# A change to a kernel

A Trainium2 kernel in Tile for eight cores. Each change is traced through the code before it is run; then its result is given, and at the end why.

## The inputs

From the reference program:

~~~python
kernel_name = 'mk_perceiver_d1_seqx_r2_02f293'
~~~

The reference program's inputs, by name, type and shape, before any split over the cores:

~~~text
x: bfloat16 [16, 64, 512]
ctx_768: bfloat16 [16, 512, 384]
L0_xattn_Wq: bfloat16 [512, 512]
L0_xattn_Wk: bfloat16 [384, 512]
L0_xattn_Wv: bfloat16 [384, 512]
L0_xattn_Wo: bfloat16 [512, 512]
L0_xattn_bo: bfloat16 [512]
L0_attn_Wq: bfloat16 [512, 512]
L0_attn_Wk: bfloat16 [512, 512]
L0_attn_Wv: bfloat16 [512, 512]
L0_attn_Wf: bfloat16 [16, 512]
L0_attn_Wg1: bfloat16 [32, 512]
L0_attn_Wg2: bfloat16 [512, 32]
L0_attn_ln_w: bfloat16 [512]
L0_attn_Wo: bfloat16 [512, 512]
L0_ffn_gate_w: bfloat16 [512, 8]
L0_ffn_w1: bfloat16 [8, 512, 2048]
L0_ffn_b1: bfloat16 [8, 2048]
L0_ffn_w2: bfloat16 [8, 2048, 512]
L0_ffn_b2: bfloat16 [8, 512]
~~~

## The kernel

This version passes the check below. Parts that the changes do not touch are left out, as marked.

~~~python
import numpy as np
import ml_dtypes
from concourse import bass, libnrt, mybir
from concourse import replica_groups as RG
from concourse.expressions import smin
BF = mybir.dt.bfloat16
F32 = mybir.dt.float32
I32 = mybir.dt.int32
U32 = mybir.dt.uint32
F16 = mybir.dt.float16
AF = mybir.ActivationFunctionType
OP = mybir.AluOpType
AX = mybir.AxisListType
ET = mybir.EngineType
CORES = ("core_a", "core_b", "hbm")
C0 = 320
PIECES = ((0, 2), (2, 3), (3, 4))
WMAX = 384
YW = 1216
def input_shard_spec():
    return {
        "x": (CORES, None, None),
        "ctx_768": (CORES, None, None),
        "L0_ffn_w1": (CORES, None, None),
        "L0_ffn_w2": (CORES, None, None),
        "L0_ffn_b1": (CORES, None),
        "L0_attn_Wq": (CORES, None),
        "L0_attn_Wk": (CORES, None),
        "L0_attn_Wv": (CORES, None),
        "L0_attn_Wo": (CORES, None),
    }
def _consts():
    idx = np.arange(128)
    ustrict = (idx[:, None] < idx[None, :]).astype(np.float32)
    e64 = np.zeros((128, 64), np.float32)
    e64[idx, idx % 64] = 1.0
    e0 = e64.copy()
    e0[:, 0] = 0.0
    packed = np.concatenate([ustrict, np.ones((128, 128), np.float32), e64, e0], axis=1)
    return packed.astype(ml_dtypes.bfloat16)
def kernel(tc, ins, outs):
    nc = tc.nc
    V, S, G, PE, SY = nc.vector, nc.scalar, nc.gpsimd, nc.tensor, nc.sync
# ... lines 44 to 46 left out
    with ctx:
        cp = ctx.enter_context(tc.sbuf_pool(name="persist", bufs=1))
        wk = ctx.enter_context(tc.sbuf_pool(name="work", bufs=2))
        order = ctx.enter_context(ExitStack())
        abctx = ExitStack()
        ab = abctx.enter_context(tc.sbuf_pool(name="ab", bufs=1))
        pk = _consts()
        cst_d = nc.inline_tensor(pk, name="cst")
        iota_d = nc.inline_tensor(np.tile(np.arange(1, 1025, dtype=np.float16), (128, 1)), name="iotac")
        io8_d = nc.inline_tensor(np.tile(np.arange(8, dtype=np.uint32), (128, 1)), name="iota8")
        cst = cp.tile([128, pk.shape[1]], BF, name="cst")
        idt = cp.tile([128, 128], BF, name="idt")
        id_d = nc.inline_tensor(np.eye(128, dtype=np.float32).astype(ml_dtypes.bfloat16), name="identc")
        ident = idt[:, :]
        ustr = cst[:, 0:128]
        ones = cst[:, 128:256]
        e64 = cst[:, 256:320]
        e0 = cst[:, 320:384]
        iota = cp.tile([128, 1024], F16, name="iota")
        io8 = cp.tile([128, 8], U32, name="io8")
        NG = 1024 + 64
        gwall = ab.tile([128, 8, NG], BF, name="gwall")
        xall = [cp.tile([128, 8, 256], BF, name=f"xall{i}") for i in range(2)]
        mall = cp.tile([128, 8, 16], BF, name="mall")
        PW = [128 * (p[1] - p[0]) for p in PIECES]
        NP = len(PIECES)
        yall = [cp.tile([128, 8, w], BF, name=f"yall{i}") for i, w in enumerate(PW)]
        fall = [cp.tile([128, 8, 256], BF, name=f"fall{i}") for i in range(2)]
        cc = ctx.enter_context(tc.collective(
            replica_groups=[list(range(8))], sems=4 + 2 * NP,
            shared_outs=[gwall[:], mall[:]] + [t[:] for t in xall + yall + fall]))
        ctxn = ab.tile([128, 8, 384], BF, name="ctxn")
        wkt = ab.tile([128, 3, 512], BF, name="wkt")
        wvt = ab.tile([128, 3, 512], BF, name="wvt")
        wqt = ab.tile([128, 4, 512], BF, name="wqt")
        wot = ab.tile([128, 4, 512], BF, name="wot")
        bot = ab.tile([1, 512], BF, name="bot")
        xb = cp.tile([128, 512], BF, name="xb")
        gwn = [ab.tile([128, 512], BF, name=f"gwn{i}") for i in range(2)]
        wfg = ab.tile([48, 512], BF, name="wfg")
        wg2 = ab.tile([128, 4, 32], BF, name="wg2")
        lnb = ab.tile([128, 512], BF, name="lnb")
        gatew = cp.tile([128, 4, 8], BF, name="gatew")
        gater = cp.tile([128, 8], BF, name="gater")
        b1n = cp.tile([16, 128], BF, name="b1n")
        b2n = cp.tile([8, 512], BF, name="b2n")
        w1 = cp.tile([128, 4, 2048], BF, name="w1")
        w2 = cp.tile([128, 16, 512], BF, name="w2")
        yT = cp.tile([128, 4, YW], BF, name="yT")
        hi = slice(64, 128)
        cin = ins["ctx_768"]
        SY.dma_start(out=idt[:], in_=id_d[:, :])
        S.dma_start(out=ctxn[:, 0:4, :], in_=cin[0].rearrange("(p n) d -> p n d", n=4))
        SY.dma_start(out=wkt[:], in_=ins["L0_xattn_Wk"].rearrange("(k p) f -> p k f", p=128))
        S.dma_start(out=ctxn[:, 4:8, :], in_=cin[1].rearrange("(p n) d -> p n d", n=4))
# ... lines 102 to 111 left out
        pid = nc.sync.partition_id()
# ... lines 113 to 122 left out
        nhalf = cp.tile([128, 8], F32, name="nhalf")
        G.memset(nhalf[:], -0.5)
        zer = cp.tile([128, 128], BF, name="zer")
# ... lines 126 to 128 left out
        def rsqrt(o, var, eps, op=OP.add):
            n = var.shape[-1]
            ve = wk.tile([128, 8], F32, name="ve", bufs=4)
            V.tensor_scalar(out=ve[:, 0:n], in0=var, scalar1=eps, scalar2=None, op0=op)
            G.tensor_tensor(out=o, in0=ve[:, 0:n], in1=nhalf[:, 0:n], op=OP.pow)
        def stats(src, eps, nm):
            st = wk.tile([128, 6], F32, name="st" + nm)
            mv = wk.tile([128, 2], F32, name="mv" + nm)
            rs = wk.tile([128, 1], F32, name="rs" + nm)
            V.bn_stats(out=st[:], in_=src)
            V.bn_aggr(out=mv[:], in_=st[:])
            rsqrt(rs[:], mv[:, 1:2], eps)
            return mv, rs
        def tp(dst_ps, src, k):
            PE.transpose(dst_ps, src, ident[0:k, 0:k])
        x2 = cp.tile([128, 512], F32, name="x2")
        x3 = cp.tile([128, 512], F32, name="x3")
        wfgT = ab.tile([128, 4, 48], BF, name="wfgT")
        wg2T = ab.tile([32, 512], BF, name="wg2T")
        b1T = cp.tile([128, 16], F32, name="b1T")
        gwmine = ab.tile([128, NG], BF, name="gwmine")
        gwc = cp.tile([128, 4, 8], F32, name="gwc")
        gch = cp.tile([128, 4, 8], BF, name="gch")
        gcl = cp.tile([128, 4, 8], BF, name="gcl")
# ... lines 153 to 155 left out
        def ptile(shape, dt=F32, name="mm"):
            return ps.tile(shape, dt, name=name, tag="mm", bufs=6)
        def ttile(shape, name="pt", dt=BF):
            return ps.tile(shape, dt, name=name, tag="pt", bufs=2)
        def transpose4(src, ncol=4, c0=0):
            pt = ttile([128, ncol, 128])
            for k in range(ncol):
                tp(pt[:, k, :], src[:, c0 + 128 * k:c0 + 128 * k + 128], 128)
            return pt
        def warm(n):
            wrm = ptile([128, 512])
            for _ in range(n):
                PE.matmul(wrm[:], zer[:, :], zmov, start=True, stop=True)
        ctxT = ab.tile([128, 3, 1024], BF, name="ctxT")
        kT = ab.tile([128, 4, 2, 512], BF, name="kT")
        vv = ab.tile([128, 8, 512], BF, name="vv")
        xn = ab.tile([128, 512], BF, name="xn")
        xnT = ab.tile([128, 4, 128], BF, name="xnT")
        DC, AC = V.tensor_copy, S.copy
        def ctx_t(b, d, ev):
            pt = ttile([128, 4, 128])
            for n in range(4):
                tp(pt[:, n, :], ctxn[:, 4 * b + n, 128 * d:128 * d + 128], 128)
            ev(ctxT[:, d, 512 * b:512 * b + 512], pt[:].rearrange("p a b -> p (a b)"))
        def kmm(pk_, m, b, d):
            PE.matmul(pk_[:], wkt[:, d, 128 * m:128 * m + 128], ctxT[:, d, 512 * b:512 * b + 512], start=d == 0, stop=d == 2)
        def vproj(n, ev):
            pv = ptile([128, 512])
            for d in range(3):
                PE.matmul(pv[:], ctxT[:, d, 128 * n:128 * n + 128], wvt[:, d, :], start=d == 0, stop=d == 2)
            ev(vv[:, n, :], pv[:])
        warm(9)
        G.tensor_tensor(out=gwn[1][hi, :], in0=gwn[1][hi, :], in1=lnb[hi, :], op=OP.mult)
# ... lines 189 to 201 left out
        mv1, rs1 = stats(xb[:], 1e-5, "1")
        def k1(m, ev):
            pk_ = ptile([128, 512])
            for d in range(3):
                kmm(pk_, m, 1, d)
            ev(kT[:, m, 1, :], pk_[:])
        k1(0, AC)
        k1(1, DC)
        V.tensor_scalar(out=xn[:], in0=xb[:], scalar1=mv1[:, 0:1], scalar2=rs1[:], op0=OP.subtract, op1=OP.mult)
        k1(2, AC)
        pt = transpose4(xn)
        DC(xnT[:], pt[:])
        k1(3, AC)
        qT = ab.tile([128, 4, 128], BF, name="qT")
# ... lines 216 to 219 left out
        V.tensor_scalar(out=qT[:], in0=pq[:], scalar1=0.125, scalar2=None, op0=OP.mult)
        cm = ab.tile([128, 4], F32, name="cm")
        cmb = ab.tile([128, 4], BF, name="cmb")
        jk = ab.tile([128, 512], BF, name="jk")
# ... lines 224 to 228 left out
        rsum = ab.tile([128, 8], F32, name="rsum")
        rrec = ab.tile([128, 8], F32, name="rrec")
        attnT = ab.tile([128, 8, 4, 128], BF, name="attnT")
        ats = {}
        def score(g):
            sps = [ptile([128, 512]) for _ in range(2)]
            for b0 in range(2):
                for u in range(2):
                    b = b0 ^ u
                    p0 = 64 * u
                    PE.matmul(sps[u][64 * b:64 * b + 64, :], qT[p0:p0 + 64, g, 64 * b:64 * b + 64], kT[p0:p0 + 64, g, b, :], start=True, stop=True)
            for u in range(2):
                h = 2 * g + u
                nm = wk.tile([128, 1], F32, name="nm", bufs=4)
                V.tensor_reduce(out=nm[:], in_=sps[u][:], axis=AX.X, op=OP.max, negate=True)
                at = wk.tile([128, 512], BF, name="at", bufs=4)
                S.activation(out=at[:], in_=sps[u][:], func=AF.Exp, bias=nm[:], scale=1.0, accum_out=rsum[:, h:h + 1])
                ats[h] = at
        def attn_t(h, ev):
            pt = transpose4(ats[h])
            ev(attnT[:, h, :, :], pt[:])
        score(0)
        pgm = ptile([128, 8])
        for k in range(4):
            PE.matmul(pgm[:], ones, gatew[:, k, :], start=k == 0, stop=k == 3)
        gmean = cp.tile([128, 8], F32, name="gmean")
        grc = cp.tile([128, 8], F32, name="grc")
        grh = cp.tile([128, 2, 8], BF, name="grh")
        V.tensor_scalar(out=gmean[:], in0=pgm[:], scalar1=1.0 / 512, scalar2=None, op0=OP.mult)
        G.tensor_tensor(out=grc[hi, :], in0=gater[hi, :], in1=gmean[hi, :], op=OP.subtract)
        G.tensor_copy(grh[hi, 0, :], grc[hi, :])
        G.tensor_tensor(out=grh[hi, 1, :], in0=grc[hi, :], in1=grh[hi, 0, :], op=OP.subtract)
        for i in range(2):
            pt = ptile([128, 4, 128])
            for k in range(4):
                PE.matmul(pt[:, k, :], gwn[i][:, 128 * k:128 * k + 128], ident, start=True, stop=False)
                PE.matmul(pt[:, k, :], cmb[:, i:i + 1].to_broadcast([128, 128]), ident, start=False, stop=True)
            (DC, AC)[i](gwmine[:, 512 * i:512 * i + 512], pt[:].rearrange("p a b -> p (a b)"))
        vproj(2, AC)
        pwg = ptile([128, 4, 8])
        for k in range(4):
            for j in range(2):
                PE.matmul(pwg[:, k, :], gwn[1][hi, 128 * k:128 * k + 128], grh[hi, j, :], start=j == 0, stop=False)
                PE.matmul(pwg[:, k, :], cmb[hi, 1:2].to_broadcast([64, 128]), grh[hi, j, :], start=False, stop=j == 1)
        AC(gwmine[:, 1024:1056], pwg[:].rearrange("p a b -> p (a b)"))
        V.tensor_tensor(out=gwmine[:, 1056:1088], in0=pwg[:].rearrange("p a b -> p (a b)"), in1=gwmine[:, 1024:1056], op=OP.subtract)
        incg = cc.remote_dma_broadcast_einops(gwall[:], gwmine[:], remote_sem=cc.sems[0], repeat="R p f -> S p R f")
        V.tensor_copy(w1[0:1, 0, 0:1], gwmine[0:1, 1087:1088])
        V.tensor_copy(w2[0:1, 0, 0:1], gwmine[0:1, 1087:1088])
        SY.dma_start(out=w1[:], in_=ins["L0_ffn_w1"][0].rearrange("(k p) f -> p k f", p=128))
        SY.dma_start(out=w2[:], in_=ins["L0_ffn_w2"][0].rearrange("(k p) f -> p k f", p=128))
        for i in range(2):
            G.memset(fall[i][:, 1:8, :], 0.0)
        dht = ab.tile([128, 16, 64], BF, name="dht")
        G.tensor_copy(dht[:], e64.unsqueeze(1).to_broadcast([128, 16, 64]))
        G.tensor_tensor(out=gwc[:], in0=gatew[:], in1=gmean[:].unsqueeze(1).to_broadcast([128, 4, 8]), op=OP.subtract)
        G.tensor_copy(gch[:], gwc[:])
        G.tensor_tensor(out=gcl[:], in0=gwc[:], in1=gch[:], op=OP.subtract)
        gv = gwall[:, :, 0:1024].rearrange("p r (a k m o) -> p r a k m o", a=2, k=4, m=2)
        gwg = gwall[:, :, 1024:1088].rearrange("p r (j c) -> p c r j", j=2)
        score(1)
        attn_t(0, DC)
        vproj(3, AC)
        attn_t(1, DC)
        vproj(4, AC)
        score(2)
        attn_t(2, AC)
        vproj(5, DC)
        attn_t(3, DC)
        vproj(6, AC)
        vproj(7, AC)
        score(3)
        pt = ttile([128, 4, 48], dt=F32)
# ... lines 302 to 308 left out
        po = ptile([128, 8, 64])
        def av(h):
            for n in range(4):
                for b in range(2):
                    PE.matmul(po[64 * b:64 * b + 64, h, :], attnT[:, h, n, 64 * b:64 * b + 64], vv[:, 4 * b + n, 64 * h:64 * h + 64], start=n == 0, stop=n == 3)
        px = ptile([128, 512])
        pxt = ptile([128, 4, 128])
        on = ab.tile([128, 512], BF, name="on")
        oT = ab.tile([128, 4, 128], BF, name="oT")
        def on_half(u):
            c = slice(256 * u, 256 * u + 256)
            V.tensor_tensor(out=on[:, c].rearrange("p (h d) -> p h d", d=64), in0=po[:, 4 * u:4 * u + 4, :], in1=rrec[:, 4 * u:4 * u + 4].unsqueeze(2).to_broadcast([128, 4, 64]), op=OP.mult)
        def ot_half(u):
            pt = transpose4(on, 2, 256 * u)
            DC(oT[:, 2 * u:2 * u + 2, :], pt[:])
        def wo_half(u):
            for k in (2 * u, 2 * u + 1):
                PE.matmul(px[:], oT[:, k, :], wot[:, k, :], start=False, stop=k == 3)
            for m in range(4):
                c = slice(128 * m, 128 * m + 128)
                for k in (2 * u, 2 * u + 1):
                    PE.matmul(pxt[:, m, :], wot[:, k, c], oT[:, k, :], start=False, stop=m == 3 and k == 3)
# ... lines 331 to 342 left out
        junk = wk.tile([1, 1], F32, name="junk")
        S.activation(out=junk[:], in_=rsum[0:1, 7:8], func=AF.Silu)
# ... lines 345 to 357 left out
        x2T = ab.tile([128, 2, 4, 128], BF, name="x2T")
        st2 = wk.tile([128, 6], F32, name="st2")
        mv2 = wk.tile([128, 2], F32, name="mv2")
        rs2 = wk.tile([128, 1], F32, name="rs2")
        AC(x2T[:, 0], pxt[:])
        V.bn_stats(out=st2[:], in_=px[:])
        V.bn_aggr(out=mv2[:], in_=st2[:])
        rsqrt(rs2[:], mv2[:, 1:2], 1e-5)
        V.tensor_tensor(out=x2T[:, 1], in0=pxt[:], in1=x2T[:, 0], op=OP.subtract)
        AC(x2[:], px[:])
        cc.wait_inc(cc.sems[0], incg, acquire=[gwall[:]])
        xT = x2T[:, 0]
        rh2 = ab.tile([128, 1], F32, name="rh2")
        V.tensor_scalar(out=rh2[:], in0=rs2[:], scalar1=0.5, scalar2=None, op0=OP.mult)
        pz = ttile([128, 16], dt=F32)
        for k in range(4):
            PE.matmul(pz[:], xT[:, k, :], wfgT[:, k, 0:16], start=k == 0, stop=k == 3)
        def proj(a, i):
            pp = ptile([128, 8, 64])
            for k in range(4):
                PE.matmul(pp[:], xT[:, k, :], gv[:, :, a, k, i, :], start=k == 0, stop=k == 3)
            return pp[:].rearrange("p r o -> p (r o)")
        pk_, pq_ = proj(0, 1), proj(0, 0)
        sg = ab.tile([128, 16], F32, name="sg")
        sh = ab.tile([128, 16], BF, name="sh")
        sl = ab.tile([128, 16], BF, name="sl")
        kn = ab.tile([128, 512], BF, name="kn")
        qn = ab.tile([128, 512], BF, name="qn")
        S.activation(out=sg[:], in_=pz[:], func=AF.Tanh, scale=rh2[:])
        S.activation(out=kn[:], in_=pk_, func=AF.Silu, scale=rs2[:])
        V.tensor_scalar(out=sg[:], in0=sg[:], scalar1=0.5, scalar2=0.5, op0=OP.mult, op1=OP.add)
        DC(sh[:], sg[:])
        V.tensor_tensor(out=sl[:], in0=sg[:], in1=sh[:], op=OP.subtract)
        S.activation(out=qn[:], in_=pq_, func=AF.Silu, scale=rs2[:])
        pds = [ptile([128, 8, 64]) for _ in range(2)]
        def decay_mm(u):
            for h in range(8 * u, 8 * u + 8):
                for j, s_ in enumerate((sh, sl)):
                    for b in range(2):
                        r = slice(64 * b, 64 * b + 64)
                        PE.matmul(pds[u][r, h % 8, :], s_[r, h:h + 1].to_broadcast([64, 64]), e0[r, :], start=j == 0, stop=j == 1)
        decay_mm(0)
        kgT = ab.tile([128, 4, 128], BF, name="kgT")
        qgT = ab.tile([128, 4, 128], BF, name="qgT")
        k2 = ab.tile([128, 512], BF, name="k2")
        rk = ab.tile([128, 16], F32, name="rk")
# ... lines 404 to 409 left out
        pt = transpose4(kn)
        AC(kgT[:], pt[:])
        pt = transpose4(qn)
        AC(qgT[:], pt[:])
        decay_mm(1)
        dT = ab.tile([128, 16, 64], BF, name="dT")
        def scan(u):
            V.tensor_tensor_scan(out=dT[:, 8 * u:8 * u + 8, :].rearrange("p h t -> p (h t)"), data0=pds[u][:].rearrange("p h t -> p (h t)"),
                                 data1=dht[:, 8 * u:8 * u + 8, :].rearrange("p h t -> p (h t)"), initial=0.0, op0=OP.mult, op1=OP.add)
        scan(0)
        scan(1)
        an = ab.tile([128, 2, 4, 64], BF, name="an")
        am = ab.tile([128, 16, 64], BF, name="am")
# ... lines 423 to 434 left out
        vg = ab.tile([128, 512], BF, name="vg")
        S.activation(out=vg[:], in_=pv_, func=AF.Silu, scale=rs2[:])
        for j in (2, 3, 0, 1):
            V.tensor_tensor(out=amv[:, j], in0=an[:, j] if j < 2 else pas[j][:], in1=dTv[:, j], op=OP.mult)
        pg = ttile([32, 128], dt=F32)
        for k in range(4):
            PE.matmul(pg[:], wfgT[:, k, 16:48], xT[:, k, :], start=k == 0, stop=k == 3)
        g1T = ab.tile([32, 128], BF, name="g1T")
        AC(g1T[:], pg[:])
        pxl = ptile([128, 8])
        for j, (i, gc) in enumerate(((0, gch), (0, gcl), (1, gch))):
            for k in range(4):
                PE.matmul(pxl[:], x2T[:, i, k, :], gc[:, k, :], start=j == 0 and k == 0, stop=j == 2 and k == 3)
        lx = cp.tile([128, 8], F32, name="lx")
        pgg = ptile([128, 512])
        PE.matmul(pgg[:], g1T[:], wg2T[:], start=True, stop=True)
        tg = ab.tile([128, 512], BF, name="tg")
        S.activation(out=tg[:], in_=pgg[:], func=AF.Tanh, scale=rh2[:])
        AC(lx[:], pxl[:])
        wgs = ab.tile([128, 32], F32, name="wgs")
        wgh = ab.tile([128, 2, 32], BF, name="wgh")
        pt3 = ttile([128, 16])
        tp(pt3[:], b1n[:], 16)
        AC(b1T[:], pt3[:])
        vs = ab.tile([128, 16, 32], BF, name="vs")
        og = ab.tile([128, 512], BF, name="og")
        ogT = ab.tile([128, 4, 128], BF, name="ogT")
        pb = [ptile([128, 8, 32]) for _ in range(2)]
        for u in range(2):
            c = slice(8 * u, 8 * u + 8)
            V.tensor_tensor(out=vs[:, c, :], in0=vg[:, 256 * u:256 * u + 256].rearrange("p (h d) -> p h d", d=32), in1=rk[:, c].unsqueeze(2).to_broadcast([128, 8, 32]), op=OP.mult)
            for h in range(8):
                for b in range(2):
                    r = slice(64 * b, 64 * b + 64)
                    PE.matmul(pb[u][r, h, :], am[r, 8 * u + h, :], vs[r, 8 * u + h, :], start=True, stop=True)
        V.tensor_reduce(out=wgs[:], in_=gwg, axis=AX.XY, op=OP.add)
        for u in range(2):
            c = slice(256 * u, 256 * u + 256)
            V.scalar_tensor_tensor(out=og[:, c], in0=tg[:, c], scalar=1.0, in1=pb[u][:].rearrange("p h d -> p (h d)"), op0=OP.add, op1=OP.mult)
            pt = transpose4(og, 2, 256 * u)
            AC(ogT[:, 2 * u:2 * u + 2, :], pt[:])
        AC(wgh[:, 0, :], wgs[:])
        V.tensor_tensor(out=wgh[:, 1, :], in0=wgs[:], in1=wgh[:, 0, :], op=OP.subtract)
        S.activation(out=junk[:], in_=ogT[0:1, 3, 0:1], func=AF.Gelu)
        mv3, rs3 = stats(og[:], 4e-5, "3")
        pl = ptile([128, 8])
        for j in range(2):
            for k in range(4):
                PE.matmul(pl[:], ogT[:, k, :], wgh[:, j, 8 * k:8 * k + 8], start=j == 0 and k == 0, stop=j == 1 and k == 3)
        py = [ptile([128, 4, 64]) for _ in range(2)]
        for u in range(2):
            for k in range(4):
                PE.matmul(py[u][:], ogT[:, k, :], gv[:, 4 * u:4 * u + 4, 1, k, 1, :], start=k == 0, stop=k == 3)
        lg = cp.tile([128, 8], F32, name="lg")
        m8 = cp.tile([128, 8], F32, name="m8")
        i8 = cp.tile([128, 8], U32, name="i8")
        M12 = cp.tile([128, 2, 8], F32, name="M12")
        msend = cp.tile([128, 8, 16], BF, name="msend")
        V.scalar_tensor_tensor(out=lg[:], in0=pl[:], scalar=rs3[:], in1=lx[:], op0=OP.mult, op1=OP.add)
        V.max(out=m8[:], in_=lg[:])
        V.max_index(out=i8[:], in_max=m8[:], in_values=lg[:])
        V.tensor_tensor(out=M12[:], in0=io8[:].unsqueeze(1).to_broadcast([128, 2, 8]), in1=i8[:, 0:2].unsqueeze(2).to_broadcast([128, 2, 8]), op=OP.is_equal)
        V.tensor_tensor(out=msend[:], in0=M12[:, 0].unsqueeze(2).to_broadcast([128, 8, 16]), in1=M12[:, 1].unsqueeze(2).to_broadcast([128, 8, 16]), op=OP.add)
        inc1 = cc.remote_dma_broadcast_einops(mall[:], msend[:], remote_sem=cc.sems[1], rearrange="R p S f -> S p R f")
        st4 = wk.tile([128, 2, 6], F32, name="st4")
        mv4 = wk.tile([128, 2], F32, name="mv4")
        rs4 = wk.tile([128, 1], F32, name="rs4")
        for u in range(2):
            c = slice(256 * u, 256 * u + 256)
            V.scalar_tensor_tensor(out=x3[:, c], in0=py[u][:].rearrange("p r o -> p (r o)"), scalar=rs3[:], in1=x2[:, c], op0=OP.mult, op1=OP.add)
            V.bn_stats(out=st4[:, u, :], in_=x3[:, c])
        V.bn_aggr(out=mv4[:], in_=st4[:])
        rsqrt(rs4[:], mv4[:, 1:2], 1e-5)
        mine = cp.tile([128, 512], BF, name="mine")
        incx = []
        for i in range(2):
            c = slice(256 * i, 256 * i + 256)
            V.tensor_scalar(out=mine[:, c], in0=x3[:, c], scalar1=mv4[:, 0:1], scalar2=rs4[:], op0=OP.subtract, op1=OP.mult)
            incx.append(cc.remote_dma_broadcast_einops(xall[i][:], mine[:, c], remote_sem=cc.sems[2 + i], repeat="R p f -> S p R f"))
        warm(6)
        cc.wait_inc(cc.sems[1], inc1, acquire=[mall[:]])
        mr = mall[:, :, 0]
        mi = cp.tile([128, 8], BF, name="mi")
        V.tensor_tensor_scan(out=mi[:], data0=ones[:, 0:8], data1=mr, initial=0.0, op0=OP.mult, op1=OP.add)
        plr = ptile([128, 8])
        PE.matmul(plr[:], ustr, mr, start=True, stop=True)
        pof = ptile([128, 8])
        PE.matmul(pof[:], ones, mi[:], start=True, stop=True)
        ofi = cp.tile([1, 8], I32, name="ofi")
        wni = cp.tile([1, 7], I32, name="wni")
        V.tensor_scalar(out=wni[:], in0=pof[0:1, 0:7], scalar1=float(WMAX), scalar2=None, op0=OP.min)
        V.tensor_copy(ofi[:], pof[0:1, :])
        slr = cp.tile([128, 8], F32, name="slr")
        V.scalar_tensor_tensor(out=slr[:], in0=plr[:], scalar=1.0, in1=mr, op0=OP.add, op1=OP.mult)
        P = cp.tile([128, 8, 128], BF, name="P")
        for r in range(8):
            V.tensor_scalar(out=P[:, r, :], in0=iota[:, 0:128], scalar1=slr[:, r:r + 1], scalar2=None, op0=OP.is_equal)
        abctx.close()
        fp = ctx.enter_context(tc.sbuf_pool(name="ffnp", bufs=1))
        why = "counts of a 0/1 mask over 1024 tokens"
        pgx = [ptile([128, 512]) for d in range(4)]
        for d in range(4):
            PE.matmul(pgx[d][:], zer[:, :], zmov, start=True, stop=False)
        _, win = nc.values_load_multi_w_load_instructions(wni[0:1, 0:7], engines=[ET.PE], min_val=0, max_val=WMAX, skip_runtime_bounds_check_because=why, bass_reorder=False)
        cnt = nc.values_load(ofi[0:1, 7:8], min_val=0, max_val=1024, skip_runtime_bounds_check_because=why)
        for i in range(2):
            cc.wait_inc(cc.sems[2 + i], incx[i], acquire=[xall[i][:]])
        with tc.If(cnt > C0):
            mw = fp.tile([128, 8], BF, name="mw")
            sw = fp.tile([128, 8], F32, name="sw")
            Pw = fp.tile([128, 8, 128], BF, name="Pw")
            xw = fp.tile([128, 4, 128], BF, name="xw")
            hw = fp.tile([128, 16, 128], BF, name="hw")
            pg_ = ttile([128, 8], dt=F32)
            V.tensor_tensor(out=mw[:], in0=mi[:], in1=mr, op=OP.subtract)
            PE.matmul(pg_[:], ustr, mr, start=True, stop=False)
            PE.matmul(pg_[:], ones, mw[:], start=False, stop=True)
            V.scalar_tensor_tensor(out=sw[:], in0=pg_[:], scalar=1.0, in1=mr, op0=OP.add, op1=OP.mult)
            V.tensor_scalar(out=sw[:], in0=sw[:], scalar1=-float(C0), scalar2=None, op0=OP.add)
            with tc.For_i(C0, cnt, 128) as c0:
                for r in range(8):
                    V.tensor_scalar(out=Pw[:, r, :], in0=iota[:, 0:128], scalar1=sw[:, r:r + 1], scalar2=None, op0=OP.is_equal)
                V.tensor_scalar(out=sw[:], in0=sw[:], scalar1=-128.0, scalar2=None, op0=OP.add)
                px_ = ttile([128, 4, 128], dt=F32)
                for d in range(4):
                    for r in range(8):
                        PE.matmul(px_[:, d, :], xall[d // 2][:, r, 128 * (d % 2):128 * (d % 2) + 128], Pw[:, r, :], start=r == 0, stop=r == 7)
                V.tensor_copy(xw[:], px_[:])
                for f in range(16):
                    ph = ttile([128, 128], dt=F32)
                    for d in range(4):
                        PE.matmul(ph[:], w1[:, d, 128 * f:128 * f + 128], xw[:, d, :], start=d == 0, stop=d == 3)
                    S.activation(out=hw[:, f, :], in_=ph[:], func=AF.Gelu, bias=b1T[:, f:f + 1], scale=1.0)
                py_ = ttile([128, 4, 128], dt=F32)
                for d in range(4):
                    for f in range(16):
                        PE.matmul(py_[:, d, :], w2[:, f, 128 * d:128 * d + 128], hw[:, f, :], start=f == 0, stop=f == 15)
                V.tensor_copy(yT[:, :, bass.ds(c0, 128)], py_[:])
        xg = fp.tile([128, 4, C0], BF, name="xg")
        hT = fp.tile([128, 16, C0], BF, name="hT")
        ysend = [fp.tile([128, 8, w], BF, name=f"ysend{i}") for i, w in enumerate(PW)]
        pwT = fp.tile([128, 8, 128], BF, name="pwT")
        wT = fp.tile([8, 128], BF, name="wT")
        dlt = cp.tile([128, 1], F32, name="dlt")
        wa = cp.tile([128, 2], F32, name="wa")
        W = cp.tile([128, 8], F32, name="W")
        Wb = cp.tile([128, 8], BF, name="Wb")
        sll = cp.tile([128, 8], F32, name="sll")
        pw = fp.tile([128, 8, 128], BF, name="pw")
        for i in range(2):
            for r in range(8):
                for j in range(2):
                    d = 2 * i + j
                    dst = pgx[d][:, 0:128] if r == 0 else pgx[d][:, bass.ds(win[r - 1], 128)]
                    PE.matmul(dst, xall[i][:, r, 128 * j:128 * j + 128], P[:, r, :], start=False, stop=r == 7)
            for j in range(2):
                (DC, AC)[j](xg[:, 2 * i + j, :], pgx[2 * i + j][:, 0:C0])
        def w1mm(f, ph=None, ds=range(4)):
            ph = ph or ptile([128, C0])
            for d in ds:
                PE.matmul(ph[:], w1[:, d, 128 * f:128 * f + 128], xg[:, d, :], start=d == 0, stop=d == 3)
            if 3 in ds:
                S.activation(out=hT[:, f, :], in_=ph[:], func=AF.Gelu, bias=b1T[:, f:f + 1], scale=1.0)
            return ph
        phs = [w1mm(f, None, (0, 1)) for f in range(2)]
        for f in range(2):
            w1mm(f, phs[f], (2, 3))
        for f in range(2, 4):
            w1mm(f)
        V.scalar_tensor_tensor(out=dlt[:], in0=m8[:, 0:1], scalar=m8[:, 1:2], in1=rs4[:], op0=OP.subtract, op1=OP.mult)
        S.activation(out=dlt[:], in_=dlt[:], func=AF.Tanh, scale=0.5)
        V.tensor_scalar(out=wa[:, 0:1], in0=dlt[:], scalar1=0.5, scalar2=0.5, op0=OP.mult, op1=OP.add)
        V.tensor_scalar(out=wa[:, 1:2], in0=dlt[:], scalar1=-0.5, scalar2=0.5, op0=OP.mult, op1=OP.add)
        V.tensor_scalar(out=M12[:, 0], in0=M12[:, 0], scalar1=wa[:, 0:1], scalar2=None, op0=OP.mult)
        V.scalar_tensor_tensor(out=W[:], in0=M12[:, 1], scalar=wa[:, 1:2], in1=M12[:, 0], op0=OP.mult, op1=OP.add)
# ... lines 610 to 612 left out
        V.scalar_tensor_tensor(out=sll[:], in0=plc[:], scalar=1.0, in1=msend[:, :, 0], op0=OP.add, op1=OP.mult)
# ... lines 614 to 624 left out
        _, offs = nc.values_load_multi_w_load_instructions(ofi[0:1, 0:7], engines=[ET.PE], min_val=0, max_val=1024, skip_runtime_bounds_check_because=why, bass_reorder=False)
        for f in range(12, 16):
            w1mm(f)
        def out_mm(i, fs, pys):
            for f in fs:
                for d in range(*PIECES[i]):
                    PE.matmul(pys[d - PIECES[i][0]][:], w2[:, f, 128 * d:128 * d + 128], hT[:, f, :], start=f == 0, stop=f == 15)
        def y_evict(i, pys):
            lo, up = PIECES[i]
            if up - lo == 1:
                DC(yT[:, lo, 0:C0 // 2], pys[0][:, 0:C0 // 2])
                AC(yT[:, lo, C0 // 2:C0], pys[0][:, C0 // 2:])
            else:
                for d in range(lo, up):
                    (DC, AC)[d % 2](yT[:, d, 0:C0], pys[d - lo][:])
        def send_back(i, between=()):
            lo, up = PIECES[i]
            between = list(between)
            for r0 in range(0, 8, 2):
                if r0 and between:
                    between.pop(0)()
                pt = (ttile if r0 % 4 == 0 else ptile)([128, 2, PW[i]], dt=BF)
                for r in range(r0, r0 + 2):
                    for d in range(lo, up):
                        src = yT[:, d, 0:128] if r == 0 else yT[:, d, bass.ds(offs[r - 1], 128)]
                        PE.transpose(pt[:, r - r0, 128 * (d - lo):128 * (d - lo) + 128], src, ident)
                (DC, AC)[(r0 // 2) % 2](ysend[i][:, r0:r0 + 2, :], pt[:])
            return cc.remote_dma_broadcast_einops(yall[i][:], ysend[i][:], remote_sem=cc.sems[4 + i], rearrange="R p S f -> S p R f")
        def combine(i, inc, es=range(-1, 8), pf=None):
            lo, up = PIECES[i]
            if es[0] < 0:
                cc.wait_inc(cc.sems[4 + i], inc, acquire=[yall[i][:]])
                pf = ptile([128, PW[i]])
            for e in es:
                if e < 0:
                    PE.matmul(pf[:], wT[:], b2n[:, 128 * lo:128 * up], start=True, stop=False)
                else:
                    PE.matmul(pf[:], pwT[:, e, :], yall[i][:, e, :], start=False, stop=e == 7)
            if es[-1] == 7:
                V.tensor_tensor(out=fall[0 if i == 0 else 1][:, 0, 128 * (i == 2):128 * (i == 2) + PW[i]], in0=pf[:], in1=x3[:, 128 * lo:128 * up], op=OP.add)
            return pf
        def deliver():
            part = [(fall[0], slice(0, 256)), (fall[1], slice(0, 128)), (fall[1], slice(128, 256))]
            for arm in tc.SwitchCoreId([ET.Pool, ET.SP], n=128):
                rk_ = arm.logical % 8
                base = arm.logical - rk_
                dst = int(RG.logical_to_physical_core_id(base))
                pa_ = libnrt.PhysicalAddress.from_phys(dst)
                if rk_:
                    for i, (t, c) in enumerate(part):
                        cc.remote_dma(t[:, rk_, c], t[:, 0, c], remote_sem=cc.sems[4 + NP + i], pid=pa_.pnc, routing_id=pa_.rid,
                                      dma_engine_mask=RG.get_dma_mask_from_physical(arm.pa.phys, dst))
                else:
                    tot = sum(bin(RG.get_dma_mask_from_physical(int(RG.logical_to_physical_core_id(base + r)), dst)).count("1") for r in range(1, 8))
                    for i, (t, c) in enumerate(part):
                        cc.wait_inc(cc.sems[4 + NP + i], tot, acquire=[t[:, 1:8, c]])
                        if i != 1:
                            j = min(i, 1)
                            SY.dma_start(out=out[:, 256 * j:256 * j + 256].rearrange("(r p) f -> p r f", p=128), in_=t[:])
        py0 = [ptile([128, C0]) for _ in range(2)]
        out_mm(0, range(16), py0)
        y_evict(0, py0)
        py1 = [ptile([128, C0])]
        py2 = [ptile([128, C0])]
        out_mm(1, range(4), py1)
        inc0 = send_back(0, [lambda f=f: out_mm(1, range(f, f + 2), py1) for f in (4, 6, 8)])
# ... lines 691 to 704 left out
~~~

## The check

Each version is built for the chip and then run in the instruction-level simulator with its race detector on. The run must end, and the outputs must be finite and agree with the reference within bounds. A version can fail by a data race, a semaphore race, a deadlock, NaN or inf, wrong values, a read of memory that it has not written, or a refusal by the build. The simulator fills memory that was never written with NaN and refuses most reads of bytes that still belong to an earlier tile. Tile gives a tile its slot at its first write; tiles of one tag take their slots in the order in which the code first writes them, while other ready work may be reordered; a deadlock over slots is found when the kernel is built. The race detector takes semaphore waits and drains, with what follows from them, as order. Queue order serves between TensorE's matmuls and transposes, except in the row-tile case below; on another engine it does not order a compute instruction's write after an earlier compute instruction's read, whatever the distance. It also counts as data races, when nothing orders them, two engines on one PSUM bank and 32-partition quadrant, reads included; two matmuls from different row tiles of one tiling mode into one bank and quadrant; and two Pool instructions in which different Q7 cores both read or both write the same 16 partitions, the cores being counted from each operand's start partition. A wait on an engine's compute instruction covers its earlier compute instructions. Most reads of SBUF or PSUM bytes last written under another tensor's name are refused, padding included.

## Change 1, to the kernel above

~~~diff
--- before.py
+++ after.py
@@ -64,17 +64,18 @@
         e0 = cst[:, 320:384]
         iota = cp.tile([128, 1024], F16, name="iota")
         io8 = cp.tile([128, 8], U32, name="io8")
-        NG = 1024 + 64
+        NG = 1024 + 72
         gwall = ab.tile([128, 8, NG], BF, name="gwall")
-        xall = [cp.tile([128, 8, 256], BF, name=f"xall{i}") for i in range(2)]
+        xall = [cp.tile([128, 8, 128], BF, name=f"xall{i}") for i in range(4)]
+        rall = cp.tile([128, 8, 16], BF, name="rall")
         mall = cp.tile([128, 8, 16], BF, name="mall")
         PW = [128 * (p[1] - p[0]) for p in PIECES]
         NP = len(PIECES)
         yall = [cp.tile([128, 8, w], BF, name=f"yall{i}") for i, w in enumerate(PW)]
         fall = [cp.tile([128, 8, 256], BF, name=f"fall{i}") for i in range(2)]
         cc = ctx.enter_context(tc.collective(
-            replica_groups=[list(range(8))], sems=4 + 2 * NP,
-            shared_outs=[gwall[:], mall[:]] + [t[:] for t in xall + yall + fall]))
+            replica_groups=[list(range(8))], sems=7 + 2 * NP,
+            shared_outs=[gwall[:], mall[:], rall[:]] + [t[:] for t in xall + yall + fall]))
         ctxn = ab.tile([128, 8, 384], BF, name="ctxn")
         wkt = ab.tile([128, 3, 512], BF, name="wkt")
         wvt = ab.tile([128, 3, 512], BF, name="wvt")
@@ -253,11 +254,13 @@
             PE.matmul(pgm[:], ones, gatew[:, k, :], start=k == 0, stop=k == 3)
         gmean = cp.tile([128, 8], F32, name="gmean")
         grc = cp.tile([128, 8], F32, name="grc")
-        grh = cp.tile([128, 2, 8], BF, name="grh")
+        grh = cp.tile([128, 2, 9], BF, name="grh")
         V.tensor_scalar(out=gmean[:], in0=pgm[:], scalar1=1.0 / 512, scalar2=None, op0=OP.mult)
         G.tensor_tensor(out=grc[hi, :], in0=gater[hi, :], in1=gmean[hi, :], op=OP.subtract)
-        G.tensor_copy(grh[hi, 0, :], grc[hi, :])
-        G.tensor_tensor(out=grh[hi, 1, :], in0=grc[hi, :], in1=grh[hi, 0, :], op=OP.subtract)
+        G.memset(grh[hi, 0, 8:9], -1.0 / 512)
+        G.memset(grh[hi, 1, 8:9], 0.0)
+        G.tensor_copy(grh[hi, 0, 0:8], grc[hi, :])
+        G.tensor_tensor(out=grh[hi, 1, 0:8], in0=grc[hi, :], in1=grh[hi, 0, 0:8], op=OP.subtract)
         for i in range(2):
             pt = ptile([128, 4, 128])
             for k in range(4):
@@ -265,16 +268,16 @@
                 PE.matmul(pt[:, k, :], cmb[:, i:i + 1].to_broadcast([128, 128]), ident, start=False, stop=True)
             (DC, AC)[i](gwmine[:, 512 * i:512 * i + 512], pt[:].rearrange("p a b -> p (a b)"))
         vproj(2, AC)
-        pwg = ptile([128, 4, 8])
+        pwg = ptile([128, 4, 9])
         for k in range(4):
             for j in range(2):
                 PE.matmul(pwg[:, k, :], gwn[1][hi, 128 * k:128 * k + 128], grh[hi, j, :], start=j == 0, stop=False)
                 PE.matmul(pwg[:, k, :], cmb[hi, 1:2].to_broadcast([64, 128]), grh[hi, j, :], start=False, stop=j == 1)
-        AC(gwmine[:, 1024:1056], pwg[:].rearrange("p a b -> p (a b)"))
-        V.tensor_tensor(out=gwmine[:, 1056:1088], in0=pwg[:].rearrange("p a b -> p (a b)"), in1=gwmine[:, 1024:1056], op=OP.subtract)
+        AC(gwmine[:, 1024:1060], pwg[:].rearrange("p a b -> p (a b)"))
+        V.tensor_tensor(out=gwmine[:, 1060:1096], in0=pwg[:].rearrange("p a b -> p (a b)"), in1=gwmine[:, 1024:1060], op=OP.subtract)
         incg = cc.remote_dma_broadcast_einops(gwall[:], gwmine[:], remote_sem=cc.sems[0], repeat="R p f -> S p R f")
-        V.tensor_copy(w1[0:1, 0, 0:1], gwmine[0:1, 1087:1088])
-        V.tensor_copy(w2[0:1, 0, 0:1], gwmine[0:1, 1087:1088])
+        V.tensor_copy(w1[0:1, 0, 0:1], gwmine[0:1, 1095:1096])
+        V.tensor_copy(w2[0:1, 0, 0:1], gwmine[0:1, 1095:1096])
         SY.dma_start(out=w1[:], in_=ins["L0_ffn_w1"][0].rearrange("(k p) f -> p k f", p=128))
         SY.dma_start(out=w2[:], in_=ins["L0_ffn_w2"][0].rearrange("(k p) f -> p k f", p=128))
         for i in range(2):
@@ -285,7 +288,7 @@
         G.tensor_copy(gch[:], gwc[:])
         G.tensor_tensor(out=gcl[:], in0=gwc[:], in1=gch[:], op=OP.subtract)
         gv = gwall[:, :, 0:1024].rearrange("p r (a k m o) -> p r a k m o", a=2, k=4, m=2)
-        gwg = gwall[:, :, 1024:1088].rearrange("p r (j c) -> p c r j", j=2)
+        gwg = gwall[:, :, 1024:1096].rearrange("p r (j c) -> p c r j", j=2)
         score(1)
         attn_t(0, DC)
         vproj(3, AC)
@@ -445,14 +448,15 @@
         for j, (i, gc) in enumerate(((0, gch), (0, gcl), (1, gch))):
             for k in range(4):
                 PE.matmul(pxl[:], x2T[:, i, k, :], gc[:, k, :], start=j == 0 and k == 0, stop=j == 2 and k == 3)
-        lx = cp.tile([128, 8], F32, name="lx")
+        lx = cp.tile([128, 9], F32, name="lx")
+        V.tensor_scalar(out=lx[:, 8:9], in0=mv2[:, 0:1], scalar1=-1.0, scalar2=None, op0=OP.mult)
         pgg = ptile([128, 512])
         PE.matmul(pgg[:], g1T[:], wg2T[:], start=True, stop=True)
         tg = ab.tile([128, 512], BF, name="tg")
         S.activation(out=tg[:], in_=pgg[:], func=AF.Tanh, scale=rh2[:])
-        AC(lx[:], pxl[:])
-        wgs = ab.tile([128, 32], F32, name="wgs")
-        wgh = ab.tile([128, 2, 32], BF, name="wgh")
+        AC(lx[:, 0:8], pxl[:])
+        wgs = ab.tile([128, 36], F32, name="wgs")
+        wgh = ab.tile([128, 2, 36], BF, name="wgh")
         pt3 = ttile([128, 16])
         tp(pt3[:], b1n[:], 16)
         AC(b1T[:], pt3[:])
@@ -477,41 +481,49 @@
         V.tensor_tensor(out=wgh[:, 1, :], in0=wgs[:], in1=wgh[:, 0, :], op=OP.subtract)
         S.activation(out=junk[:], in_=ogT[0:1, 3, 0:1], func=AF.Gelu)
         mv3, rs3 = stats(og[:], 4e-5, "3")
-        pl = ptile([128, 8])
+        pl = ptile([128, 9])
         for j in range(2):
             for k in range(4):
-                PE.matmul(pl[:], ogT[:, k, :], wgh[:, j, 8 * k:8 * k + 8], start=j == 0 and k == 0, stop=j == 1 and k == 3)
+                PE.matmul(pl[:], ogT[:, k, :], wgh[:, j, 9 * k:9 * k + 9], start=j == 0 and k == 0, stop=j == 1 and k == 3)
         py = [ptile([128, 4, 64]) for _ in range(2)]
         for u in range(2):
             for k in range(4):
                 PE.matmul(py[u][:], ogT[:, k, :], gv[:, 4 * u:4 * u + 4, 1, k, 1, :], start=k == 0, stop=k == 3)
-        lg = cp.tile([128, 8], F32, name="lg")
+        lg = cp.tile([128, 9], F32, name="lg")
         m8 = cp.tile([128, 8], F32, name="m8")
         i8 = cp.tile([128, 8], U32, name="i8")
         M12 = cp.tile([128, 2, 8], F32, name="M12")
         msend = cp.tile([128, 8, 16], BF, name="msend")
         V.scalar_tensor_tensor(out=lg[:], in0=pl[:], scalar=rs3[:], in1=lx[:], op0=OP.mult, op1=OP.add)
-        V.max(out=m8[:], in_=lg[:])
-        V.max_index(out=i8[:], in_max=m8[:], in_values=lg[:])
+        mine = cp.tile([128, 512], BF, name="mine")
+        st4 = wk.tile([128, 2, 6], F32, name="st4")
+        mv4 = wk.tile([128, 2], F32, name="mv4")
+        rs4 = cp.tile([128, 1], F32, name="rs4")
+        rsend = cp.tile([128, 16], BF, name="rsend")
+        def x3_half(u):
+            c = slice(256 * u, 256 * u + 256)
+            V.scalar_tensor_tensor(out=x3[:, c], in0=py[u][:].rearrange("p r o -> p (r o)"), scalar=rs3[:], in1=x2[:, c], op0=OP.mult, op1=OP.add)
+            S.activation(out=mine[:, c], in_=x3[:, c], func=AF.Identity, bias=lg[:, 8:9], scale=1.0)
+        incx = [0] * 4
+        def gather_x(i):
+            incx[i] = cc.remote_dma_broadcast_einops(xall[i][:], mine[:, 128 * i:128 * i + 128], remote_sem=cc.sems[2 + i], repeat="R p f -> S p R f")
+        V.max(out=m8[:], in_=lg[:, 0:8])
+        x3_half(0)
+        V.max_index(out=i8[:], in_max=m8[:], in_values=lg[:, 0:8])
+        gather_x(0)
         V.tensor_tensor(out=M12[:], in0=io8[:].unsqueeze(1).to_broadcast([128, 2, 8]), in1=i8[:, 0:2].unsqueeze(2).to_broadcast([128, 2, 8]), op=OP.is_equal)
         V.tensor_tensor(out=msend[:], in0=M12[:, 0].unsqueeze(2).to_broadcast([128, 8, 16]), in1=M12[:, 1].unsqueeze(2).to_broadcast([128, 8, 16]), op=OP.add)
         inc1 = cc.remote_dma_broadcast_einops(mall[:], msend[:], remote_sem=cc.sems[1], rearrange="R p S f -> S p R f")
-        st4 = wk.tile([128, 2, 6], F32, name="st4")
-        mv4 = wk.tile([128, 2], F32, name="mv4")
-        rs4 = wk.tile([128, 1], F32, name="rs4")
+        x3_half(1)
+        for i in range(1, 4):
+            gather_x(i)
         for u in range(2):
-            c = slice(256 * u, 256 * u + 256)
-            V.scalar_tensor_tensor(out=x3[:, c], in0=py[u][:].rearrange("p r o -> p (r o)"), scalar=rs3[:], in1=x2[:, c], op0=OP.mult, op1=OP.add)
-            V.bn_stats(out=st4[:, u, :], in_=x3[:, c])
+            V.bn_stats(out=st4[:, u, :], in_=x3[:, 256 * u:256 * u + 256])
         V.bn_aggr(out=mv4[:], in_=st4[:])
         rsqrt(rs4[:], mv4[:, 1:2], 1e-5)
-        mine = cp.tile([128, 512], BF, name="mine")
-        incx = []
-        for i in range(2):
-            c = slice(256 * i, 256 * i + 256)
-            V.tensor_scalar(out=mine[:, c], in0=x3[:, c], scalar1=mv4[:, 0:1], scalar2=rs4[:], op0=OP.subtract, op1=OP.mult)
-            incx.append(cc.remote_dma_broadcast_einops(xall[i][:], mine[:, c], remote_sem=cc.sems[2 + i], repeat="R p f -> S p R f"))
-        warm(6)
+        G.tensor_copy(rsend[:], rs4[:].to_broadcast([128, 16]))
+        incr = cc.remote_dma_broadcast_einops(rall[:], rsend[:], remote_sem=cc.sems[6], repeat="R p f -> S p R f")
+        warm(5)
         cc.wait_inc(cc.sems[1], inc1, acquire=[mall[:]])
         mr = mall[:, :, 0]
         mi = cp.tile([128, 8], BF, name="mi")
@@ -532,44 +544,48 @@
         abctx.close()
         fp = ctx.enter_context(tc.sbuf_pool(name="ffnp", bufs=1))
         why = "counts of a 0/1 mask over 1024 tokens"
-        pgx = [ptile([128, 512]) for d in range(4)]
-        for d in range(4):
+        pgx = [ptile([128, 512]) for d in range(4)] + [ttile([128, 512], dt=F32)]
+        for d in range(5):
             PE.matmul(pgx[d][:], zer[:, :], zmov, start=True, stop=False)
         _, win = nc.values_load_multi_w_load_instructions(wni[0:1, 0:7], engines=[ET.PE], min_val=0, max_val=WMAX, skip_runtime_bounds_check_because=why, bass_reorder=False)
         cnt = nc.values_load(ofi[0:1, 7:8], min_val=0, max_val=1024, skip_runtime_bounds_check_because=why)
-        for i in range(2):
+        for i in range(4):
             cc.wait_inc(cc.sems[2 + i], incx[i], acquire=[xall[i][:]])
+        cc.wait_inc(cc.sems[6], incr, acquire=[rall[:]])
+        spare = [ptile([128, 512]) for _ in range(2)]
         with tc.If(cnt > C0):
             mw = fp.tile([128, 8], BF, name="mw")
+            rw = fp.tile([128, 8], F32, name="rw")
+            V.tensor_copy(rw[:], rall[:, :, 0])
             sw = fp.tile([128, 8], F32, name="sw")
             Pw = fp.tile([128, 8, 128], BF, name="Pw")
             xw = fp.tile([128, 4, 128], BF, name="xw")
             hw = fp.tile([128, 16, 128], BF, name="hw")
-            pg_ = ttile([128, 8], dt=F32)
+            pg_ = spare[1][:, 0:8]
             V.tensor_tensor(out=mw[:], in0=mi[:], in1=mr, op=OP.subtract)
-            PE.matmul(pg_[:], ustr, mr, start=True, stop=False)
-            PE.matmul(pg_[:], ones, mw[:], start=False, stop=True)
-            V.scalar_tensor_tensor(out=sw[:], in0=pg_[:], scalar=1.0, in1=mr, op0=OP.add, op1=OP.mult)
+            PE.matmul(pg_, ustr, mr, start=True, stop=False)
+            PE.matmul(pg_, ones, mw[:], start=False, stop=True)
+            V.scalar_tensor_tensor(out=sw[:], in0=pg_, scalar=1.0, in1=mr, op0=OP.add, op1=OP.mult)
             V.tensor_scalar(out=sw[:], in0=sw[:], scalar1=-float(C0), scalar2=None, op0=OP.add)
             with tc.For_i(C0, cnt, 128) as c0:
                 for r in range(8):
-                    V.tensor_scalar(out=Pw[:, r, :], in0=iota[:, 0:128], scalar1=sw[:, r:r + 1], scalar2=None, op0=OP.is_equal)
+                    V.tensor_scalar(out=Pw[:, r, :], in0=iota[:, 0:128], scalar1=sw[:, r:r + 1], scalar2=rw[:, r:r + 1], op0=OP.is_equal, op1=OP.mult)
                 V.tensor_scalar(out=sw[:], in0=sw[:], scalar1=-128.0, scalar2=None, op0=OP.add)
-                px_ = ttile([128, 4, 128], dt=F32)
+                px_ = spare[0][:].rearrange("p (d t) -> p d t", d=4)
                 for d in range(4):
                     for r in range(8):
-                        PE.matmul(px_[:, d, :], xall[d // 2][:, r, 128 * (d % 2):128 * (d % 2) + 128], Pw[:, r, :], start=r == 0, stop=r == 7)
-                V.tensor_copy(xw[:], px_[:])
+                        PE.matmul(px_[:, d, :], xall[d][:, r, :], Pw[:, r, :], start=r == 0, stop=r == 7)
+                V.tensor_copy(xw[:], px_)
                 for f in range(16):
-                    ph = ttile([128, 128], dt=F32)
+                    ph = spare[1][:, 128 * (f % 4):128 * (f % 4) + 128]
                     for d in range(4):
-                        PE.matmul(ph[:], w1[:, d, 128 * f:128 * f + 128], xw[:, d, :], start=d == 0, stop=d == 3)
-                    S.activation(out=hw[:, f, :], in_=ph[:], func=AF.Gelu, bias=b1T[:, f:f + 1], scale=1.0)
-                py_ = ttile([128, 4, 128], dt=F32)
+                        PE.matmul(ph, w1[:, d, 128 * f:128 * f + 128], xw[:, d, :], start=d == 0, stop=d == 3)
+                    S.activation(out=hw[:, f, :], in_=ph, func=AF.Gelu, bias=b1T[:, f:f + 1], scale=1.0)
+                py_ = spare[0][:].rearrange("p (d t) -> p d t", d=4)
                 for d in range(4):
                     for f in range(16):
                         PE.matmul(py_[:, d, :], w2[:, f, 128 * d:128 * d + 128], hw[:, f, :], start=f == 0, stop=f == 15)
-                V.tensor_copy(yT[:, :, bass.ds(c0, 128)], py_[:])
+                V.tensor_copy(yT[:, :, bass.ds(c0, 128)], py_)
         xg = fp.tile([128, 4, C0], BF, name="xg")
         hT = fp.tile([128, 16, C0], BF, name="hT")
         ysend = [fp.tile([128, 8, w], BF, name=f"ysend{i}") for i, w in enumerate(PW)]
@@ -581,14 +597,22 @@
         Wb = cp.tile([128, 8], BF, name="Wb")
         sll = cp.tile([128, 8], F32, name="sll")
         pw = fp.tile([128, 8, 128], BF, name="pw")
-        for i in range(2):
+        rsb = fp.tile([128, C0], F32, name="rsb")
+        def window(d, r):
+            return pgx[d][:, 0:128] if r == 0 else pgx[d][:, bass.ds(win[r - 1], 128)]
+        def gather_mm(d):
             for r in range(8):
-                for j in range(2):
-                    d = 2 * i + j
-                    dst = pgx[d][:, 0:128] if r == 0 else pgx[d][:, bass.ds(win[r - 1], 128)]
-                    PE.matmul(dst, xall[i][:, r, 128 * j:128 * j + 128], P[:, r, :], start=False, stop=r == 7)
-            for j in range(2):
-                (DC, AC)[j](xg[:, 2 * i + j, :], pgx[2 * i + j][:, 0:C0])
+                PE.matmul(window(d, r), xall[d][:, r, :], P[:, r, :], start=False, stop=r == 7)
+        def gather_evict(d):
+            V.tensor_tensor(out=xg[:, d, :], in0=pgx[d][:, 0:C0], in1=rsb[:], op=OP.mult)
+        for d in range(3):
+            gather_mm(d)
+        for r in range(8):
+            PE.matmul(window(4, r), rall[:, r, 0:1].to_broadcast([128, 128]), P[:, r, :], start=False, stop=r == 7)
+        AC(rsb[:], pgx[4][:, 0:C0])
+        gather_mm(3)
+        for d in range(4):
+            gather_evict(d)
         def w1mm(f, ph=None, ds=range(4)):
             ph = ph or ptile([128, C0])
             for d in ds:
@@ -649,11 +673,11 @@
                         src = yT[:, d, 0:128] if r == 0 else yT[:, d, bass.ds(offs[r - 1], 128)]
                         PE.transpose(pt[:, r - r0, 128 * (d - lo):128 * (d - lo) + 128], src, ident)
                 (DC, AC)[(r0 // 2) % 2](ysend[i][:, r0:r0 + 2, :], pt[:])
-            return cc.remote_dma_broadcast_einops(yall[i][:], ysend[i][:], remote_sem=cc.sems[4 + i], rearrange="R p S f -> S p R f")
+            return cc.remote_dma_broadcast_einops(yall[i][:], ysend[i][:], remote_sem=cc.sems[7 + i], rearrange="R p S f -> S p R f")
         def combine(i, inc, es=range(-1, 8), pf=None):
             lo, up = PIECES[i]
             if es[0] < 0:
-                cc.wait_inc(cc.sems[4 + i], inc, acquire=[yall[i][:]])
+                cc.wait_inc(cc.sems[7 + i], inc, acquire=[yall[i][:]])
                 pf = ptile([128, PW[i]])
             for e in es:
                 if e < 0:
@@ -672,12 +696,12 @@
                 pa_ = libnrt.PhysicalAddress.from_phys(dst)
                 if rk_:
                     for i, (t, c) in enumerate(part):
-                        cc.remote_dma(t[:, rk_, c], t[:, 0, c], remote_sem=cc.sems[4 + NP + i], pid=pa_.pnc, routing_id=pa_.rid,
+                        cc.remote_dma(t[:, rk_, c], t[:, 0, c], remote_sem=cc.sems[7 + NP + i], pid=pa_.pnc, routing_id=pa_.rid,
                                       dma_engine_mask=RG.get_dma_mask_from_physical(arm.pa.phys, dst))
                 else:
                     tot = sum(bin(RG.get_dma_mask_from_physical(int(RG.logical_to_physical_core_id(base + r)), dst)).count("1") for r in range(1, 8))
                     for i, (t, c) in enumerate(part):
-                        cc.wait_inc(cc.sems[4 + NP + i], tot, acquire=[t[:, 1:8, c]])
+                        cc.wait_inc(cc.sems[7 + NP + i], tot, acquire=[t[:, 1:8, c]])
                         if i != 1:
                             j = min(i, 1)
                             SY.dma_start(out=out[:, 256 * j:256 * j + 256].rearrange("(r p) f -> p r f", p=128), in_=t[:])
~~~

### Trace

1. The diff, hunk by hunk.
 - `NG` becomes 1096. `xall` becomes four [128,8,128] tiles. `rall` [128,8,16] is new. `sems=7 + 2 * NP` = 13.
 - `grh` gets a ninth column, filled by two Pool memsets.
 - `pwg` is [128,4,9], and `gwmine` columns 1024:1060 and 1060:1096 take it. The w1/w2 marker copies read column 1095.
 - `gwg` covers 1024:1096.
 - `lx` gets column 8 from `mv2`. `wgs` and `wgh` are 36 wide.
 - `pl` and `lg` are 9 wide. `x3_half` writes `mine` on ScalarE. There are four `gather_x` sends on sems 2..5 and `rsend` on sem 6. `rs4` moves to `cp`.
 - `pgx` gains a fifth bank in tag "pt". `spare` takes two "mm" tiles for the `If` body.
 - The gather is per d, with an `rsb` multiply at eviction.
 - The `yall` and `fall` semaphores move to 7.. and 7+NP...

2. Semaphores. With NP = 3: gwall 0, mall 1, xall 2..5, rall 6, yall 7..9, fall 10..12, which is 13 in all. Could an index still overlap? `cc.sems[2 + i]` has i up to 3, so 5. `send_back` and `combine` both use 7+i, and `deliver` uses 7+NP+i in its send and its wait. Each semaphore has one kind of sender and one waiter, so no wait can be met by another transfer's increments. The left-out tail was not shown.

3. The mean column. `pwg[:, k, 8]` sums `gwn[1][hi, ...]` plus the `cmb` term against `grh[hi, 0, 8:9]` = -1/512, a power of two and exact in bf16, and against 0.0 for j=1. Each `k` group finishes its four matmuls before the next `start=True`, so the bank-wide clear destroys no open sum. `pwg` is 36 fp32 = 144 bytes, within one bank.

4. Layout of the widened gate. `gwmine[:, 1024:1060]` is the rounded part and 1060:1096 the residue. With `j=2` the view has c = 36, so `V.tensor_reduce(out=wgs[:], in_=gwg, axis=AX.XY` yields [128,36] summed over 8 ranks and 2 parts. `wgh[:, j, 9 * k:9 * k + 9]` runs 0:9, 9:18, 18:27, 27:36. Offsets such as 18 bytes are odd in elements but a multiple of 2 bytes, which the Trainium skill's SBUF page requires of bf16. Column 1095 is the last residue element and is written.

5. Are the `grh` writers safe among the Q7 cores? Both memsets, the copy and the subtract start every operand at partition 64, so each core stays on the same partitions. Columns 0:8 and 8:9 of both rows are all written before `pwg` reads nine.

6. Is `lg[:, 8]` the negated mean of x3? x3 = py·rs3 + x2, and `lx[:, 8:9]` = -mean(px) from `mv2`, where `AC(x2[:], px[:])` copies the same px. So `pl[:, 8]`·rs3 + lx[8] = -mean(x3), up to rounding. V writes lx column 8 and `AC(lx[:, 0:8], pxl[:])` the rest; all nine are set before the read. `V.max` and `V.max_index` take `lg[:, 0:8]`, so the ninth column cannot be chosen as an expert.

7. `mine` writers and sends. `x3_half(0)` fills columns 0:256 before `gather_x(0)` sends 0:128. `x3_half(1)` fills 256:512 before sends 1..3. The writer is now `S.activation(... AF.Identity, bias=lg[:, 8:9])` with fp32 [128,1] bias, a legal operand; identity is filler in every table set, per the Trainium skill's ScalarE page. `py[u]` is read by V only.

8. `rs4` is written by Pool in `rsqrt`, then `G.tensor_copy(rsend[:], rs4[:].to_broadcast([128, 16]))` fills all 16 columns from partition 0. `rall` is filled remotely, and `acquire=[rall[:]]` stands before its first reader, `rw` or the window(4, r) matmul. All sends precede these waits in the code, so no core waits for a peer that cannot have sent.

9. PSUM slots. "mm" has 6 and "pt" 2, eight banks. First writes in mm: plr, pof, pgx[0..3], then spare[1] (pg_), then spare[0]. plr and pof are read by V (`slr`, `wni`, `ofi`) before the `If`, so two slots free for spare. The next mm tile is `phs[0]`, which can wait for the spare slots. pgx[4] holds one pt slot until `AC(rsb[:], pgx[4][:, 0:C0])`; no pt tile is needed for that read. Could the hold be circular? The readers of pgx need only P, xall, rall and SBUF tiles, so no cycle appears.

10. Inside the loop, f = 0 writes spare[1] columns 0:128, f = 1 128:256, f = 4 columns 0:128 again, f = 15 384:512. ScalarE reads one quarter while PE might write another in the same bank: a collision? All these accesses belong to one tile, and Tile serializes same-bank accesses by two engines within a tensor. `px_` is copied to `xw` before `py_` rewrites spare[0], a tracked write after read. In px_, group d=1 starts after d=0 completed, so cleared bits do no harm. `pg_` is fully read into `sw` before ph reuses its columns.

11. spare is created before the `If` but first written in it, spare[0] inside `For_i`. With cnt ≤ C0 nothing reads it outside, so no unwritten byte is read.

12. Gather arithmetic. Each bank is zeroed with `start=True, stop=False` over 512 columns, now for five. Windows end at most at 384 + 128 = 512. window(4, r) uses a stationary of 128 equal columns, so every partition of column t receives the token's rs. `xg` = pgx·rsb, one PSUM input and one SBUF input; unfilled slots are 0·0. For d = 0, r = 0 goes to 0:128; r = 4 to win[3]; r = 7 to win[6].

13. Overflow path: `Pw` = is_equal·rw with two fp32 pointer scalars, so xw carries the scale already, and its w1 pass agrees. rs rounded to bf16 adds about 2^-9 relative error, of the same size as the old rounding of `mine`; the routing weights still use fp32 `rs4`.

14. Space: cp gains roughly 0.3 KiB, gwall 128 bytes, fp about 1.3 KiB for `rsb`; the total cannot be formed.

15. Nothing certain was found. The riskiest new access is the outer-scope `spare` tiles first written inside the `If` and loop, closed by the plr/pof reads that precede it and by same-bank serialization within a tile; next is the scale through pgx[4], closed by the wait on sem 6. The forecast is that the version passes, with some doubt left on slot handling across the `If`.

Verdict before the run: it passes the check (chance of passing: 76 in 100).

### Result

The version passed the check.

## Why change 1 passed

A near version deadlocked:

~~~text
concourse.bass_interp.DeadlockException: Deadlock detected!
Tile pt_1070 (needed by I-1062, BassTileConditionalBlock from kernel.py::555) is waiting for a slot of tag 'pt' (without tag= or offset=, a tile's tag is its name) of pool 'psA' (bufs=2); only 1 of that tag's slots is held (by pt_1029), but this control-flow block can't start until as many are free as its body uses.
If the tiles on a line above must be live at the same time, raise bufs= for their tag or give some of them another tag.
Core 0, ins I-1307, InstMatmult from kernel.py::604 deadlocked waiting for instruction I-1062, BassTileConditionalBlock from kernel.py::555 to start in instruction I-1307
[cut]
~~~

From that version to this one:

~~~diff
--- before.py
+++ after.py
@@ -553,4 +553,5 @@
             cc.wait_inc(cc.sems[2 + i], incx[i], acquire=[xall[i][:]])
         cc.wait_inc(cc.sems[6], incr, acquire=[rall[:]])
+        spare = [ptile([128, 512]) for _ in range(2)]
         with tc.If(cnt > C0):
             mw = fp.tile([128, 8], BF, name="mw")
@@ -561,9 +562,9 @@
             xw = fp.tile([128, 4, 128], BF, name="xw")
             hw = fp.tile([128, 16, 128], BF, name="hw")
-            pg_ = ttile([128, 8], dt=F32)
+            pg_ = spare[1][:, 0:8]
             V.tensor_tensor(out=mw[:], in0=mi[:], in1=mr, op=OP.subtract)
-            PE.matmul(pg_[:], ustr, mr, start=True, stop=False)
-            PE.matmul(pg_[:], ones, mw[:], start=False, stop=True)
-            V.scalar_tensor_tensor(out=sw[:], in0=pg_[:], scalar=1.0, in1=mr, op0=OP.add, op1=OP.mult)
+            PE.matmul(pg_, ustr, mr, start=True, stop=False)
+            PE.matmul(pg_, ones, mw[:], start=False, stop=True)
+            V.scalar_tensor_tensor(out=sw[:], in0=pg_, scalar=1.0, in1=mr, op0=OP.add, op1=OP.mult)
             V.tensor_scalar(out=sw[:], in0=sw[:], scalar1=-float(C0), scalar2=None, op0=OP.add)
             with tc.For_i(C0, cnt, 128) as c0:
@@ -571,19 +572,19 @@
                     V.tensor_scalar(out=Pw[:, r, :], in0=iota[:, 0:128], scalar1=sw[:, r:r + 1], scalar2=rw[:, r:r + 1], op0=OP.is_equal, op1=OP.mult)
                 V.tensor_scalar(out=sw[:], in0=sw[:], scalar1=-128.0, scalar2=None, op0=OP.add)
-                px_ = ttile([128, 4, 128], dt=F32)
+                px_ = spare[0][:].rearrange("p (d t) -> p d t", d=4)
                 for d in range(4):
                     for r in range(8):
                         PE.matmul(px_[:, d, :], xall[d][:, r, :], Pw[:, r, :], start=r == 0, stop=r == 7)
-                V.tensor_copy(xw[:], px_[:])
+                V.tensor_copy(xw[:], px_)
                 for f in range(16):
-                    ph = ttile([128, 128], dt=F32)
+                    ph = spare[1][:, 128 * (f % 4):128 * (f % 4) + 128]
                     for d in range(4):
-                        PE.matmul(ph[:], w1[:, d, 128 * f:128 * f + 128], xw[:, d, :], start=d == 0, stop=d == 3)
-                    S.activation(out=hw[:, f, :], in_=ph[:], func=AF.Gelu, bias=b1T[:, f:f + 1], scale=1.0)
-                py_ = ttile([128, 4, 128], dt=F32)
+                        PE.matmul(ph, w1[:, d, 128 * f:128 * f + 128], xw[:, d, :], start=d == 0, stop=d == 3)
+                    S.activation(out=hw[:, f, :], in_=ph, func=AF.Gelu, bias=b1T[:, f:f + 1], scale=1.0)
+                py_ = spare[0][:].rearrange("p (d t) -> p d t", d=4)
                 for d in range(4):
                     for f in range(16):
                         PE.matmul(py_[:, d, :], w2[:, f, 128 * d:128 * d + 128], hw[:, f, :], start=f == 0, stop=f == 15)
-                V.tensor_copy(yT[:, :, bass.ds(c0, 128)], py_[:])
+                V.tensor_copy(yT[:, :, bass.ds(c0, 128)], py_)
         xg = fp.tile([128, 4, C0], BF, name="xg")
         hT = fp.tile([128, 16, C0], BF, name="hT")
~~~

The easiest place to break was PSUM slots around `with tc.If(cnt > C0):`. Tag "pt" has `bufs=2`, and the change adds a fifth zeroed bank there, `ttile([128, 512], dt=F32)`, which stays live until `AC(rsb[:], pgx[4][:, 0:C0])` after the block.

In the near version the body took its own "pt" tiles (`pg_`, `px_`, `ph`, `py_`). The message gives the rule: the block "can't start until as many are free as its body uses". One slot was held by pt_1029, which must be `pgx[4]`: it is the only "pt" tile that is written before the block and still read after it. It could be released only after the gather, yet I-1307, an InstMatmult at the position of `gather_mm`'s matmul, waited for block I-1062 to start. That is a cycle.

Here the line `spare = [ptile([128, 512]) for _ in range(2)]` with the views `spare[0][:]` and `spare[1][:, ...]` leaves no "pt" tile in the body. Tag "mm" has `bufs=6`: four banks of `pgx` plus two for `spare` make exactly six. Slots are taken at first write, inside the block, but `plr` and `pof` have their readers (`slr`, `wni`, `ofi`) before it, so two can be free. Reusing the two banks in the body is ordered because Tile serializes same-bank access by two engines within a tensor. The kernel before the change also used "pt" in the body, but held no "pt" tile across the block: its four `pgx` tiles were all "mm".

On a chip. No chip run of this version is shown, and a pass in the simulator leaves that open.

The trace in hindsight. The forecast was right. Step 9 decided it: four `pgx` and two `spare` tiles fill six "mm" slots, and `plr` and `pof` are read beforehand. Its reason for no cycle is false: "The readers of pgx need only P, xall, rall and SBUF tiles". In the near version the gather matmul I-1307 also waited for block I-1062 to start, and the block waited for free slots of tag 'pt'. The same step's "no pt tile is needed for that read" is true, but misses that two "pt" tiles in the body would have been enough to deadlock. The trace never says that the body gave up its "pt" tiles, which is what saves it. The result settles the doubt in step 15 on slots across the `If`. Steps 2 and 14 left open the unprinted tail and the space total.

To carry over. When a change keeps a PSUM tile live across a Tile `If`, count for each tag the slots held outside and those the body uses, because the block starts only when the slots that its body still has to take are free and the matmuls that would release the held tile may wait for the block.
